# A change to a kernel

A Trainium2 kernel in raw Bass. Each change is traced through the code before it is run; then its result is given, and at the end why.

## The inputs

From the reference program:

~~~python
kernel_name = 'mk_prb_d4_jaxref_r8_c8f0d7'
~~~

The reference program's inputs, by name, type and shape:

~~~text
L0_attn_hidden_states: float32 [4, 1024, 256]
L0_attn_w_qkv: float32 [768, 256]
L0_attn_b_qkv: float32 [768]
L0_ffn_Wsh_up: float32 [2, 256, 128]
L0_ffn_Wsh_down: float32 [2, 128, 256]
L0_ffn_Wrt_up: float32 [16, 256, 128]
L0_ffn_Wrt_down: float32 [16, 128, 256]
L0_ffn_W_router: float32 [256, 16]
L1_attn_wq: float32 [256, 256]
L1_attn_wk: float32 [256, 256]
L1_attn_wv: float32 [256, 256]
L1_attn_wo: float32 [256, 256]
L1_attn_lq1: float32 [32]
L1_attn_lk1: float32 [32]
L1_attn_lq2: float32 [32]
L1_attn_lk2: float32 [32]
L1_ffn_gate_cp: float32 [2033]
L1_ffn_up_cp: float32 [2033]
L1_ffn_down_cp: float32 [2033]
L2_attn_norm1_w: float32 [256]
L2_attn_norm1_b: float32 [256]
L2_attn_norm2_w: float32 [256]
L2_attn_norm2_b: float32 [256]
L2_attn_time_decay: float32 [256]
L2_attn_time_faaaa: float32 [256]
L2_attn_Wr: float32 [256, 256]
L2_attn_Wk: float32 [256, 256]
L2_attn_Wv: float32 [256, 256]
L2_attn_Wo: float32 [256, 256]
L2_attn_time_mix_r: float32 [1, 1, 256]
L2_attn_time_mix_k: float32 [1, 1, 256]
L2_attn_time_mix_v: float32 [1, 1, 256]
L2_attn_Wcr: float32 [256, 256]
L2_attn_Wck: float32 [256, 768]
L2_attn_Wcv: float32 [768, 256]
L2_attn_cm_mix: float32 [1, 1, 256]
L2_ffn_w_gate_up: float32 [2048, 256]
L2_ffn_w_proj: float32 [256, 1024]
L3_attn_w_qkv: float32 [768, 256]
L3_attn_b_qkv: float32 [768]
L3_attn_w_out: float32 [256, 256]
L3_attn_b_out: float32 [256]
L3_ffn_gate_w: float32 [8, 256]
L3_ffn_w_up: float32 [704, 256]
L3_ffn_w_gate: float32 [704, 256]
L3_ffn_w_down: float32 [256, 704]
L3_ffn_up_A: float32 [8, 16, 256]
L3_ffn_up_B: float32 [8, 704, 16]
L3_ffn_gate_A: float32 [8, 16, 256]
L3_ffn_gate_B: float32 [8, 704, 16]
L3_ffn_down_A: float32 [8, 16, 704]
L3_ffn_down_B: float32 [8, 256, 16]
~~~

## The kernel

This version passes the check below. Parts that the changes do not touch are left out, as marked.

~~~python
import concourse.bass as bass
from concourse import mybir
from contextlib import ExitStack, contextmanager
import numpy as np
F32 = mybir.dt.float32
F16 = mybir.dt.float16
BF16 = mybir.dt.bfloat16
F32R = mybir.dt.float32r
U32 = mybir.dt.uint32
ALU = mybir.AluOpType
ACT = mybir.ActivationFunctionType
AX = mybir.AxisListType
RMAX = bass.bass_isa.ReduceOp.max
RADD = bass.bass_isa.ReduceOp.add
B, S, D = 4, 1024, 256
P = 128
H = P // 2
NT = S // P
KD = D // P
CH = 512
NC = S // CH
TC = CH // P
HD = 16
NM = 16
LN_EPS = 1e-5
RMS_EPS = 1.1920929e-07
# ... lines 27 to 32 stand in the diff
M3 = -(-H3 // P)
LAMBDA_INIT = 0.2
NSEG = 6
GROUP = 64
ARENA = 49584
QT = 256
# ... lines 39 to 44 stand in the diff
def stage(nc, *names, pool=False):
    with ExitStack() as ctx:
        sems = [ctx.enter_context(nc.semaphore(n)) for n in names]
        with nc.Block(no_gpsimd_drain=not pool) as block:
            yield (block, *sems)
        for s in sems:
            nc.sync.sem_clear(s)
        nc.all_engine_barrier(sem_only=True)
class Steps:
    def __init__(self, engine, sem):
        self.engine, self.sem, self.count = engine, sem, 0
    def __call__(self, instruction):
        self.count += 1
        instruction.then_inc(self.sem, 1)
        self.engine.wait_ge(self.sem, self.count)
# ... lines 60 to 64 left out
def tiles_of(dram):
    return dram.rearrange("b (t p) n -> p (b t) n", p=P)
def fetch_next(sp, m, src, batch):
    sp.sem_clear(m.x_in)
    for chunk_stored in m.stored:
        sp.sem_clear(chunk_stored)
    sp.dma_start(m.x[:, :, :], tiles_of(src)[:, bass.ds(batch * NT + NT, NT), :]).then_inc(m.x_in, 16)
def store_sums(sp, m, dst, batch, added):
    for t in range(0, NT, TC):
        sp.wait_ge(added, t + TC)
        sp.dma_start(tiles_of(dst)[:, bass.ds(batch * NT + t, TC), :], m.acc[:, t:t + TC, :]).then_inc(m.stored[t // TC], 16)
class Arena:
    def __init__(self, tensor, start=0):
        self.tensor, self.at = tensor, start
    def take(self, *dims, dtype=F32):
        n = int(np.prod(dims))
        words = n if dtype in (F32, F32R, U32) else -(-n // 2)
        ap = self.tensor[:, self.at:self.at + words]
        self.at += words
        assert self.at <= self.tensor.shape[1], self.at
# ... lines 85 to 103 stand in the diff
                nonlocal n
                pool.affine_select(out=out, in_=out, compare_op=compare, fill=fill, base=base, pattern=pattern,
                                   channel_multiplier=channel_multiplier).then_inc(selected, 1)
                n += 1
                pool.wait_ge(selected, n)
# ... lines 109 to 116 left out
            for last in (H - 1, P - 1):
                place(m.mask_row[:, 1, H:P], ALU.not_equal, 0.0, -last, [[0, H]])
                place(m.mask_row[:, 1, 0:H], ALU.not_equal, 1.0, -last, [[0, H]])
# ... lines 120 to 125 stand in the diff
            dve.wait_ge(selected, 1)
            dve.tensor_copy(m.ident_h[:, :], m.ident[:, :])
            dve.tensor_copy(m.ident_b[:, :], m.ident[:, :])
        @block.sync
        def _(sp):
            sp.dma_start(m.x[:, :, :], rows(io.x[0])).then_inc(m.x_in, 16)
            for c in range(NC):
                sp.dma_start(m.sums[B, c * CH:(c + 1) * CH, :], io.x[B, c * CH:(c + 1) * CH, :]).then_inc(m.stored[c], 16)
            n = 0
            for i, (cos, sin) in enumerate(((io.cos0, io.sin0), (io.cos3, io.sin3))):
# ... lines 136 to 141 stand in the diff
        @block.sync
        def _(sp):
            for i in range(0, len(early), 2):
                sp.dma_start(*early[i]).then_inc(early_in[i] if isinstance(early_in, list) else early_in, 16)
            if fetch is not None:
                sp.wait_ge(m.x_in, 16)
                sp.sem_clear(m.x_in)
                sp.dma_start(m.x[:, :, :], rows(fetch[0])).then_inc(m.x_in, 16)
            for dst, src in late[0::2]:
                sp.dma_start(dst, src).then_inc(late_in, 16)
        @block.scalar
        def _(act):
            for i in range(1, len(early), 2):
                act.dma_start(*early[i]).then_inc(early_in[i] if isinstance(early_in, list) else early_in, 16)
            for dst, src in late[1::2]:
                act.dma_start(dst, src).then_inc(late_in, 16)
class Normalisation:
    SEMAPHORES = ("src_in", "stats", "std_in", "std_done", "rstd_in", "normed", "tile_turned", "pair_stored")
    def __init__(self, m, src, dst, dst_t, sems, fetched=False, bias=None, scale_w=None, scale_b=None, after=None):
        self.m, self.src, self.dst, self.dst_t, self.fetched, self.bias = m, src, dst, dst_t, fetched, bias
        self.scale_w, self.scale_b = scale_w, scale_b
        self.after = after
        self.bank = 4 if after is None else 0
# ... lines 165 to 170 left out
    def vector(self, dve, weights=None):
# ... lines 172 to 193 left out
    def tensor(self, pe):
        for t in range(NT):
            pe.wait_ge(self.normed, t + 1)
            for k in range(KD):
                at = (2 * k + t % 2) * P
                last = pe.transpose(self.m.ps[:, self.bank + t // 2, at:at + P], self.dst[:, t, k * P:(k + 1) * P],
                                    self.m.ident[:, :])
            last.then_inc(self.turned, 1)
# ... lines 202 to 226 left out
        def _(dve):
            norm.vector(dve)
        @block.tensor
        def _(pe):
            norm.tensor(pe)
        @block.scalar
        def _(act):
            norm.scalar(act)
# ... lines 235 to 238 left out
        first = Normalisation(m, m.acc, f.xn, m.xn_t, sems[:n], fetched=True)
# ... lines 240 to 242 left out
        def _(dve):
            first.vector(dve)
            second.vector(dve)
        @block.tensor
        def _(pe):
            first.tensor(pe)
            second.tensor(pe)
        @block.scalar
        def _(act):
            first.scalar(act)
            second.scalar(act)
        @block.gpsimd
        def _(pool):
            pool.memset(f.h_t[:, :, 0:1], 0.0)
# ... lines 257 to 264 left out
    half = HD // 2
# ... lines 266 to 405 left out
class MaximumPass:
    SEMAPHORES = ("score_pair_in", "score_pair_out", "max_steps", "max_split", "max_rows_set_0", "max_rows_set_1")
    def __init__(self, m, a, sems):
        self.m, self.a, self.maps = m, a, 4
        self.pair_in, self.pair_out, self.steps, self.split_done, *self.rows_set = sems
        self.step_count = 0
        self.items, self.done = [], {}
# ... lines 413 to 423 left out
        self.banks, self.share = [], {}
    def share_out(self, slots, group):
        total = 0.0
        for key, number, banks in slots:
# ... lines 428 to 435 left out
    def tensor_item(self, pe, n):
# ... lines 437 to 441 left out
        before = [i for i in range(n) if self.banks[i] == self.banks[n]]
# ... lines 443 to 450 left out
        _, g, j, qt, c = self.items[n]
# ... lines 452 to 454 left out
        if diag:
            for i in range(2):
                for odd in range(2):
                    half = slice(H * odd, H * odd + H)
                    pe.matmul(out[:, odd, w - P + H * i:w - P + H * i + H], m.mask_row[half, i, :],
                              m.mask_col[half, i, half], start=(i == 0), stop=False, skip_group_check=True)
        for odd in range(2):
            half = slice(H * odd, H * odd + H)
# ... lines 463 to 465 left out
    def step(self, dve, instruction):
        self.step_count += 1
        instruction.then_inc(self.steps, 1)
        dve.wait_ge(self.steps, self.step_count)
    def tensor_share(self, pe, key):
        for n in self.share.get(key, ()):
            self.tensor_item(pe, n)
    def vector_share(self, dve, key):
        for n in self.share.get(key, ()):
            self.vector_item(dve, n)
    def vector_start(self, dve):
        self.step(dve, dve.memset(self.a.mp[:, :, :, :], NEG))
    def vector_item(self, dve, n):
        a, out = self.a, self.pair_banks(n)
        dve.wait_ge(self.pair_in, n + 1)
        if self.items[n][0] == "turn":
            g = self.items[n][1]
            if g >= 2:
                dve.wait_ge(self.rows_set[g % 2], 16 * self.maps * (g // 2))
# ... lines 485 to 487 left out
        _, g, j, qt, c = self.items[n]
        w = min(CH, (qt + 1) * P - c * CH)
        dve.reduce_max(a.mp[:, 2 * j:2 * j + 2, qt, c], out[:, :, 0:w], AX.X).then_inc(self.pair_out, 1)
        if n in self.done:
            dve.wait_ge(self.pair_out, n + 1)
            mt = a.mt[:, g % 2, :, :].rearrange("p t (h s) -> p h t s", s=2)
# ... lines 494 to 511 stand in the diff
    units = [(c, g, kt) for c in range(NC) for g in range(groups) for kt in range(TC * (c + 1))]
    n_units = len(units)
    last_of = [max(n for n, u in enumerate(units) if u[:2] == (c, g)) for c in range(NC) for g in range(groups)]
# ... lines 515 to 527 left out
    def on_diagonal(n):
        return units[n][2] // TC == units[n][0]
    def first_query(n):
        c, g, kt = units[n]
# ... lines 532 to 539 stand in the diff
                fetch_next(sp, m, fetch, batch)
            if store is not None:
                store_sums(sp, m, store, batch, added)
        @block.tensor
        def _(pe):
            def score(v):
# ... lines 546 to 549 left out
                if v >= 2:
                    pe.wait_ge(exped, v - 1)
                for odd in range(2):
                    half = slice(H * odd, H * odd + H)
# ... lines 554 to 573 left out
            def turn(t, half):
# ... lines 575 to 636 left out
        def _(dve):
            step = Steps(dve, steps)
            keep = m.tri[:, :].unsqueeze(1).broadcast_to([P, 2, P])
            def add(t):
                dve.wait_ge(projected, t + 1)
                dve.scalar_tensor_tensor(m.acc[:, t, :], m.ps[:, project_bank(t), D:2 * D], out_scale, m.acc[:, t, :],
                                         ALU.mult, ALU.add).then_inc(added, 1)
# ... lines 644 to 648 left out
            def give(t, half):
# ... lines 650 to 654 left out
                sums = m.ps[:, turn_bank(u), :].rearrange("p (h c) -> p h c", c=width)
# ... lines 656 to 667 left out
                else:
# ... lines 669 to 678 left out
                    dve.tensor_tensor(y, y, a.z[:, half, :], ALU.subtract).then_inc(given, 1)
# ... lines 680 to 685 left out
                    add(t)
            def keep_sums(unit):
                dve.wait_ge(summed, last_of[unit] + 1)
# ... lines 689 to 695 stand in the diff
                    if on_diagonal(n):
                        dve.wait_ge(exped, v + 1)
                        diag = a.p[:, v % ring, :, q0:q0 + P]
# ... lines 699 to 707 left out
def attention_memory(m, ar, heads, vd, groups, ring):
# ... lines 709 to 718 left out
        a.mp = ar.take(4, NT, 2)
# ... lines 720 to 722 left out
    base = ar.at
# ... lines 724 to 732 left out
    a.xn = pre.take(NT, D)
# ... lines 734 to 738 left out
    ar = Arena(data)
    f.inter = ar.take(3, CH)
    f.gate = ar.take(2, CH)
    ar = Arena(parts)
# ... lines 743 to 745 left out
def gated_ffn(nc, m, f, wg, wu, wd, rms, batch, store):
    ni = F1 // P
    units = NC * ni
    with stage(nc, "x_high", "x_low", "upped", "silued", "gated", "high", "low", "square_even", "square_odd", "summed",
# ... lines 750 to 759 left out
        def _(sp):
            store_sums(sp, m, store, batch, added)
# ... lines 762 to 894 left out
        if rms:
            @block.gpsimd
            def _(pool):
                for n in range(units):
# ... lines 899 to 908 left out
                        pool.wait_ge(square_odd, n // 2 + 1)
                    if i >= 1:
                        if i >= 2:
# ... lines 912 to 933 stand in the diff
        if part == 0:
            self.step = Steps(dve, self.steps)
            lg = m.ps[:, 1, 0:NT * E_RT].rearrange("p (t e) -> p t e", e=E_RT)
            dve.wait_ge(self.logits, 1)
            self.step(dve.reduce_max(mx, lg, AX.X))
            dve.tensor_tensor(f.prob[:, :, :], lg, spread(), ALU.subtract).then_inc(self.shifted, 1)
        step = self.step
        if part == 1:
            dve.wait_ge(self.exped, 1)
# ... lines 943 to 945 left out
            for t in range(NT):
                dve.max(f.top[:, t, :], f.prob[:, t, :]).then_inc(self.steps, 1)
            step.count += NT
        if part == 2:
            dve.wait_ge(self.steps, step.count)
            for t in range(NT):
                dve.max_index(f.idx[:, t, :], f.top[:, t, :], f.prob[:, t, :]).then_inc(self.steps, 1)
            step.count += NT
# ... lines 954 to 1050 stand in the diff
               pool=True) as \
            (block, windows_in, basis_in_0, basis_in_1, formed, steps, turned, stored, split):
        basis_in = (basis_in_0, basis_in_1)
        basis_gu = io.basis.rearrange("s (t p) n -> t p s n", p=P)
        basis_d = io.basis.rearrange("s (h p c) n -> h c p s n", p=P, c=4)
        tiles = [("gu", t) for t in range(nt)] + [("d", t) for t in range(nt)]
        units = []
        for n, (kind, t) in enumerate(tiles):
# ... lines 1059 to 1065 left out
        def _(sp):
            for i, win in enumerate((io.win_gate, io.win_up)):
                sp.dma_start(f.win[:, i, :, :], rows(win)).then_inc(windows_in, 16)
            for h in range(KD):
                sp.dma_start(f.win[:, 2, 4 * h:4 * h + 4, :],
                             io.win_down.rearrange("(h p c) s -> h p c s", p=P, c=4)[h]).then_inc(windows_in, 16)
# ... lines 1072 to 1103 left out
        def _(act):
            for i, (n, win, out) in enumerate(units):
                act.wait_ge(turned, i + 1)
                turned_w = m.ps[:, i % 2, 0:D].rearrange("p (k n) -> p k n", k=KD)
                if i >= 2:
                    act.wait_ge(split, i - 1)
                act.activation(out[0], turned_w, ACT.Copy).then_inc(stored, 1)
                act.activation(f.whole[:, i % 2, :, :], turned_w, ACT.Copy).then_inc(stored, 1)
        @block.gpsimd
        def _(pool):
            for i, (n, win, out) in enumerate(units):
                pool.wait_ge(stored, 2 * (i + 1))
                pool.tensor_tensor(out[1], f.whole[:, i % 2, :, :], out[0].bitcast(F32), ALU.subtract).then_inc(split, 1)
# ... lines 1117 to 1120 left out
        def _(sp):
            for i, src in enumerate((io.lq1, io.lk1, io.lq2, io.lk2)):
                sp.dma_start(f.lqk[:, i, :], src.partition_broadcast(P)).then_inc(lam_in, 16)
# ... lines 1124 to 1134 left out
        def _(act):
            act.wait_ge(dots, 1)
            act.activation(m.small[:, 2:4], m.small[:, 0:2], ACT.Exp).then_inc(exped, 1)
# ... lines 1138 to 1187 left out
        def _(act):
            for u in range(len(outs)):
                act.wait_ge(turned, u + 1)
                act.activation(outs[u], m.ps[:, u % 4, :].bitcast(BF16)[:, 0:4 * P].rearrange("p (i n) -> p i n", n=P),
                               ACT.Copy).then_inc(stored, 1)
# ... lines 1193 to 1195 left out
        def _(dve):
            dve.wait_ge(*weights)
            dve.tensor_scalar(w.omix[:, :, :], w.mix[:, :, :], -1.0, 1.0, ALU.mult, ALU.add)
        @block.scalar
        def _(act):
            act.wait_ge(*weights)
            act.activation(w.decay[:, :], w.td[:, :], ACT.Exp).then_inc(steps, 1)
            act.wait_ge(steps, 1)
            act.activation(w.decay[:, :], w.decay[:, :], ACT.Exp, scale=-1.0)
            act.activation(w.bonus[:, :], w.tf[:, :], ACT.Exp)
# ... lines 1206 to 1218 left out
        def _(sp):
            fetch_next(sp, m, fetch, batch)
# ... lines 1221 to 1364 left out
        def _(pool):
            pool.wait_ge(maxes, 1)
            pool.partition_all_reduce(f.red_all[:, 0:2], f.red[:, 0:2], P, RMAX).then_inc(maxes_all, 1)
            pool.wait_ge(sums, 1)
            pool.partition_all_reduce(f.red_all[:, 2:4], f.red[:, 2:4], P, RADD).then_inc(sums_all, 1)
# ... lines 1370 to 1404 left out
        units = NQ * M3
        tiles = QT // P
        slots = []
# ... lines 1408 to 1411 left out
        mp = MaximumPass(m, a, max_sems)
# ... lines 1413 to 1440 left out
                        mp.tensor_share(pe, ("first", n))
# ... lines 1442 to 1476 left out
                        mp.tensor_share(pe, ("down", q))
# ... lines 1478 to 1534 left out
            def add(q):
                mp.vector_share(dve, ("down", q))
                dve.wait_ge(downed, q + 1)
                for j in range(tiles):
                    t = q * tiles + j
                    dve.tensor_tensor(m.acc[:, t, :], m.acc[:, t, :], m.ps[:, 3, j * D:(j + 1) * D],
                                      ALU.add).then_inc(added, 1)
# ... lines 1542 to 1571 left out
        def _(sp):
            fetch_next(sp, m, fetch, batch)
            mp.sync_rows(sp)
def program(nc, io, out):
    with ExitStack() as ctx:
        def sb(name, shape, dt=F32):
            return ctx.enter_context(nc.sbuf_tensor(name, shape, dt))
        m = Memory()
        m.ps = ctx.enter_context(nc.psum_tensor("ps", [P, 8, CH], F32))
        m.x = sb("x_next", [P, NT, D])
        m.sums = nc.dram_tensor("sums", (B + 1, S, D), F32, kind="Internal").ap()
        m.x_in = ctx.enter_context(nc.semaphore("next_in"))
        m.stored = [ctx.enter_context(nc.semaphore(f"sums_stored_{c}")) for c in range(NC)]
        m.ident = sb("ident", [P, P])
        m.ident_h = sb("ident_h", [P, P], F16)
        m.ident_b = sb("ident_b", [P, P], BF16)
        m.mask_row = sb("mask_row", [P, 2, P], BF16)
# ... lines 1589 to 1594 stand in the diff
        m.sin = sb("sin", [P, 2, NT, HD])
# ... lines 1596 to 1602 stand in the diff
        early_done, late_done = 0, 0
        @contextmanager
        def place(name, words, dt=F32):
            with nc.sbuf_tensor(name, [P, words], dt) as tensor:
                yield tensor
        def start(arena):
            ar = Arena(arena)
            m.acc = ar.take(NT, D)
            m.xn_t = ar.take(KD, S)
            return ar
        with place("arena0", ARENA) as arena:
# ... lines 1614 to 1643 stand in the diff
            ar = start(arena)
            wqkv = ar.take(KD, 3 * D)
            wo = ar.take(KD, D)
            turn = (ar.take(2 * NM * HD), ar.take(2 * NM * HD))
# ... lines 1648 to 1675 left out
        rest = ARENA - fixed - split
        with place("arena2", fixed) as arena, place("weights2", split, F32R) as parts:
# ... lines 1678 to 1688 left out
            late = [(w.wr, rows(io.wr2)), (w.wk, rows(io.wk2)), (w.wv, rows(io.wv2)), (w.wo, rows(io.wo2)),
# ... lines 1690 to 1791 left out
            def _(sp):
                for chunk_stored in m.stored:
                    sp.wait_ge(chunk_stored, 16)
# ... lines 1795 to 1814 left out
def lay_out(v):
    v = {k: np.asarray(x) for k, x in v.items()}
    t = np.ascontiguousarray
    x = v["L0_attn_hidden_states"]
    o = {"x": np.concatenate([x, np.zeros_like(x[:1])])}
    h = np.arange(NM)[:, None] * 3 * HD + np.arange(HD)[None, :]
# ... lines 1821 to 1828 stand in the diff
    o["cos3"], o["sin3"] = rotation_tables(1.0, S)
    for n in "qkvo":
        o[f"w{n}1"] = t(v[f"L1_attn_w{n}"].T)
# ... lines 1832 to 1838 left out
    for n, key in (("mix_r", "time_mix_r"), ("mix_k", "time_mix_k"), ("mix_v", "time_mix_v"), ("mix_c", "cm_mix"),
                   ("td", "time_decay"), ("tf", "time_faaaa"), ("n1w", "norm1_w"), ("n1b", "norm1_b"),
                   ("n2w", "norm2_w"), ("n2b", "norm2_b")):
# ... lines 1842 to 1865 left out
def kernel(**inputs):
# ... lines 1867 to 1870 left out
    io = Memory()
    io.__dict__.update({n: nc.dram_tensor(n, a.shape, mybir.dt.from_np(a.dtype), kind="ExternalInput").ap()
# ... lines 1873 to 1877 left out
~~~

## The check

Each version is built for the chip and then run in the instruction-level simulator with its race detector on. The run must end, and the outputs must be finite and agree with the reference within bounds. A version can fail by a data race, a semaphore race, a deadlock, NaN or inf, wrong values, a read of memory that it has not written, or a refusal by the build. The simulator fills memory that was never written with NaN and refuses most reads of bytes that still belong to an earlier tile. The race detector takes semaphore waits and drains, with what follows from them, as order. Queue order serves between TensorE's matmuls and transposes, except in the row-tile case below; on another engine it does not order a compute instruction's write after an earlier compute instruction's read, whatever the distance. It also counts as data races, when nothing orders them, two engines on one PSUM bank and 32-partition quadrant, reads included; two matmuls from different row tiles of one tiling mode into one bank and quadrant; and two Pool instructions in which different Q7 cores both read or both write the same 16 partitions, the cores being counted from each operand's start partition. A wait on an engine's compute instruction covers its earlier compute instructions. Most reads of SBUF or PSUM bytes last written under another tensor's name are refused, padding included.

## Change 1, to the kernel above

~~~diff
--- before.py
+++ after.py
@@ -27,6 +27,8 @@
 NEG = -1.0e30
 KEEP = 3.0e38
 E_SH, E_RT, F0 = 2, 16, 128
+SLOT_TILES = 2 * NT + E_RT
+EXPERT = 2 * KD * F0
 F1 = 1024
 F2 = 768
 H3, E3, R3 = 704, 8, 16
@@ -39,6 +41,9 @@
 NQ = S // QT
 MIXED = M3 + 4
 M_ROW = 48
+LEAD = 2
+COMBINED = 15
+WAITING = 20
 class Memory:
     pass
 @contextmanager
@@ -85,19 +90,28 @@
         return view(ap if dtype == ap.dtype else ap.bitcast(dtype), *dims)
 def rows(dram, p=P):
     return dram.rearrange("(k p) n -> p k n", p=p)
-def setup_constants(nc, m, io):
-    with stage(nc, "cleared", "selected", "psum_cleared", "tables_in", pool=True) as (block, cleared, selected, psum_cleared, tables_in):
+def setup_constants(nc, m, f, io):
+    with stage(nc, "cleared", "selected", "psum_cleared", "tables_in", "zeroed", pool=True) as \
+            (block, cleared, selected, psum_cleared, tables_in, zeroed):
         @block.gpsimd
         def _(pool):
             pool.memset(m.ident[:, :], 0.0).then_inc(cleared, 1)
             pool.memset(m.mask_row[:, :, :], 0.0).then_inc(cleared, 1)
             pool.memset(m.mask_col[:, :, :], 0.0).then_inc(cleared, 1)
             pool.memset(m.tri[:, :], KEEP).then_inc(cleared, 1)
+            pool.memset(f.before[:, :], 1.0).then_inc(cleared, 1)
+            pool.memset(f.ones[:, :], 1.0)
+            pool.memset(f.zeros[:, :], 0.0).then_inc(zeroed, 1)
+            pool.iota(f.full_tiles[:, :, :], [[0, E_RT], [P, NT]], base=0, channel_multiplier=0,
+                      allow_small_or_imprecise_dtypes=True)
+            pool.iota(f.tile_number[:, :, :], [[1, SLOT_TILES], [0, E_RT]], base=0, channel_multiplier=0,
+                      allow_small_or_imprecise_dtypes=True)
             pool.memset(m.ones_col[:, :], 1.0)
+            pool.memset(m.ones_row[:, :], 1.0)
             pool.iota(m.iota16[:, :], [[1, 16]], base=0, channel_multiplier=0, allow_small_or_imprecise_dtypes=True)
             pool.iota(m.iota_x[:, :], [[1, E3], [0, R3]], base=0, channel_multiplier=0,
                       allow_small_or_imprecise_dtypes=True)
-            pool.wait_ge(cleared, 4)
+            pool.wait_ge(cleared, 5)
             pool.affine_select(out=m.ident[:, :], in_=m.ident[:, :], compare_op=ALU.not_equal, fill=1.0,
                                base=0, pattern=[[-1, P]], channel_multiplier=1).then_inc(selected, 1)
             def place(out, compare, fill, base, pattern, channel_multiplier=1):
@@ -120,6 +134,8 @@
                 place(m.mask_col[:, 1, :], ALU.not_equal, NEG, -last, [[0, P]])
             pool.affine_select(out=m.tri[:, :], in_=m.tri[:, :], compare_op=ALU.is_ge, fill=0.0,
                                base=0, pattern=[[1, P]], channel_multiplier=-1).then_inc(selected, 1)
+            pool.affine_select(out=f.before[:, :], in_=f.before[:, :], compare_op=ALU.is_ge, fill=0.0,
+                               base=-1, pattern=[[1, P]], channel_multiplier=-1).then_inc(selected, 1)
         @block.vector
         def _(dve):
             dve.memset(m.ps[:, :, :], 0.0).then_inc(psum_cleared, 1)
@@ -136,6 +152,9 @@
                 sp.dma_start(m.cos[:, i, :, :], rows(cos)).then_inc(tables_in, 16)
                 sp.dma_start(m.sin[:, i, :, :], rows(sin)).then_inc(tables_in, 16)
                 n += 2
+            sp.wait_ge(zeroed, 1)
+            sp.dma_start(m.slots_x.rearrange("(i p) d -> p i d", p=P),
+                         f.zeros[:, :].unsqueeze(1).broadcast_to([P, SLOT_TILES, D])).then_inc(m.slots_zeroed, 16)
             sp.wait_ge(tables_in, 16 * n)
 def load_weights(nc, m, early, early_in, late=(), late_in=None, fetch=None):
     with stage(nc) as (block,):
@@ -494,18 +513,23 @@
             self.step(dve, dve.tensor_reduce(a.mf[:, :, :], a.mp[:, :, :, :], AX.X, ALU.max, negate=True))
             self.step(dve, dve.tensor_copy(mt[:, :, :, 0], a.mf[:, :, :]))
             dve.tensor_tensor(mt[:, :, :, 1], a.mf[:, :, :], mt[:, :, :, 0], ALU.subtract).then_inc(self.split_done, 1)
-    def sync_rows(self, sp):
-        for n, item in enumerate(self.items):
-            if item[0] == "turn":
-                g = item[1]
+    def sync_share(self, sp, key):
+        for n in self.share.get(key, ()):
+            if self.items[n][0] == "turn":
+                g = self.items[n][1]
                 sp.wait_ge(self.pair_out, n + 1)
                 for h in range(self.maps):
                     r0 = M_ROW + 64 * (h % 2)
                     sp.dma_start(self.a.q[r0:r0 + 2, (g * self.maps + h) // 2, :],
                                  self.a.mrow[2 * h:2 * h + 2, g % 2, :]).then_inc(self.rows_set[g % 2], 16)
+    def sync_end(self, sp):
         for rows_set in self.rows_set:
             sp.wait_ge(rows_set, 16 * NM // 2)
-def attention(nc, m, a, maps, width, wout, out_scale, batch, fetch=None, store=None):
+    def sync_rows(self, sp):
+        for key in self.share:
+            self.sync_share(sp, key)
+        self.sync_end(sp)
+def attention(nc, m, a, maps, width, wout, out_scale, batch, fetch=None, store=None, routed=None):
     groups, pairs = NM // maps, maps // 2
     ring = a.p.shape[1]
     lag = 2
@@ -532,8 +556,18 @@
         return max(kt * P, c * CH) - c * CH
     diagonals = [sum(on_diagonal(i) for i in range(n)) for n in range(n_units + 1)]
     with stage(nc, "scored", "exped", "masked", "summed", "evac", "turned", "steps", "given", "y_turned", "y_stored",
-               "projected", "added") as \
+               "projected", "added", pool=routed is not None) as \
             (block, scored, exped, masked, summed, evac, turned, steps, given, y_turned, y_stored, projected, added):
+        if routed is not None:
+            @block.gpsimd
+            def _(pool):
+                for made_stored in m.made_stored:
+                    pool.wait_ge(made_stored, 16 * SLOT_TILES // 8)
+                for t in range(NT):
+                    for r in range(2):
+                        pool.indirect_dma_start(routed.back[:, r, t, :], None, m.slots_y[:, :],
+                                                bass.IndirectOffsetOnAxis(routed.slot[:, r, t:t + 1], 0)
+                                                ).then_inc(m.combined_in, 16)
         @block.sync
         def _(sp):
             if fetch is not None:
@@ -689,7 +723,15 @@
                 if unit >= places:
                     dve.wait_ge(turned, halves * TC)
                 dve.tensor_copy(a.o[:, unit % places, :], m.ps[:, unit % 2, :]).then_inc(evac, 1)
+            def combine(t):
+                for r in range(2):
+                    step(dve.scalar_tensor_tensor(m.acc[:, t, :], routed.back[:, r, t, :], routed.top[:, t, r:r + 1],
+                                                  m.acc[:, t, :], ALU.mult, ALU.add))
             for block in range(n_blocks + lag):
+                if routed is not None and block == COMBINED:
+                    dve.wait_ge(m.combined_in, 16 * 2 * NT)
+                if routed is not None and 0 <= block - COMBINED < NT:
+                    combine(block - COMBINED)
                 for v in range(2 * block, 2 * block + 2) if block < n_blocks else ():
                     n = v // pairs
                     q0 = first_query(n)
@@ -912,22 +954,38 @@
                             pool.wait_ge(summed, adds(n - 1))
                         pool.tensor_tensor(f.acc[:, c, :], f.acc[:, c, :], f.sq[:, n % 2, :], ALU.add).then_inc(summed, 1)
 class Routing:
-    SEMAPHORES = ("logits", "route_steps", "shifted", "exped")
-    PARTS = 4
+    SEMAPHORES = ("logits", "route_steps", "shifted", "exped", "chosen", "ranked", "tiles_known", "placed")
+    PARTS = 5
     def __init__(self, m, f, w_router, sems):
         self.m, self.f, self.w_router = m, f, w_router
-        self.logits, self.steps, self.shifted, self.exped = sems
-    def tensor(self, pe):
+        (self.logits, self.steps, self.shifted, self.exped, self.chosen, self.ranked, self.tiles_known,
+         self.placed) = sems
+    def tensor_logits(self, pe):
         m = self.m
         for t in range(NT):
             for k in range(KD):
                 last = pe.matmul(m.ps[:, 1, t * E_RT:(t + 1) * E_RT], m.xn_t[:, k, t * P:(t + 1) * P],
                                  self.w_router[:, k, :], start=(k == 0), stop=(k == KD - 1))
         last.then_inc(self.logits, 1)
+    def tensor_ranks(self, pe, bank):
+        m, f = self.m, self.f
+        self.bank = bank
+        pe.wait_ge(self.chosen, 1)
+        flat = f.chosen[:, :, :].rearrange("p t e -> p (t e)")
+        pe.matmul(m.ps[:, bank, 0:NT * E_RT], f.before[:, :], flat, start=True, stop=False, skip_group_check=True)
+        for t in range(NT - 1):
+            later = NT - 1 - t
+            pe.matmul(m.ps[:, bank, (t + 1) * E_RT:NT * E_RT].rearrange("p (t e) -> p t e", e=E_RT), f.ones[:, :],
+                      f.chosen[:, t, :].unsqueeze(1).broadcast_to([P, later, E_RT]), start=False,
+                      stop=(t == NT - 2), skip_group_check=True)
+        for t in range(NT):
+            last = pe.matmul(m.ps[:, bank, NT * E_RT:(NT + 1) * E_RT], f.ones[:, :], f.chosen[:, t, :],
+                             start=(t == 0), stop=(t == NT - 1), skip_group_check=True)
+        last.then_inc(self.ranked, 1)
     def scalar(self, act):
         act.wait_ge(self.shifted, 1)
         act.activation(self.f.prob[:, :, :], self.f.prob[:, :, :], ACT.Exp).then_inc(self.exped, 1)
-    def vector(self, dve, part):
+    def vector(self, dve, part, bank=None):
         m, f = self.m, self.f
         mx = m.small[:, 0:NT]
         spread = lambda: mx.unsqueeze(2).broadcast_to([P, NT, E_RT])
@@ -954,97 +1012,231 @@
             dve.wait_ge(self.steps, step.count)
             step(dve.tensor_copy(f.idxf[:, :, :], f.idx[:, :, :]))
         if part == 3:
-            for t in range(NT):
-                for r, out in enumerate((f.gate_w, f.prob)):
-                    dve.tensor_scalar(out[:, t, :], m.iota16[:, :], f.idxf[:, t, r:r + 1], f.top[:, t, r:r + 1],
-                                      ALU.is_equal, ALU.mult).then_inc(self.steps, 1)
-            step.count += 2 * NT
+            numbers = m.iota16[:, :].unsqueeze(1).broadcast_to([P, NT, E_RT])
+            for r in range(2):
+                dve.tensor_tensor(f.one_hot[:, r, :, :], numbers,
+                                  f.idxf[:, :, r:r + 1].broadcast_to([P, NT, E_RT]), ALU.is_equal).then_inc(self.steps, 1)
+            step.count += 2
             dve.wait_ge(self.steps, step.count)
-            step(dve.tensor_tensor(f.gate_w[:, :, :], f.gate_w[:, :, :], f.prob[:, :, :], ALU.add))
-def experts(nc, m, f, a, w_router, wup, wdown, weights, batch, fetch):
-    ne = E_SH + E_RT
-    units = NC * ne
+            dve.tensor_tensor(f.chosen[:, :, :], f.one_hot[:, 0, :, :], f.one_hot[:, 1, :, :],
+                              ALU.add).then_inc(self.chosen, 1)
+        if part == 4:
+            counts = m.ps[:, bank, NT * E_RT:(NT + 1) * E_RT]
+            ranks = m.ps[:, bank, 0:NT * E_RT].rearrange("p (t e) -> p t e", e=E_RT)
+            need, upto, first = (f.few[:, i, :] for i in range(3))
+            dve.wait_ge(self.ranked, 1)
+            step(dve.tensor_tensor(f.over[:, :, :], counts.unsqueeze(2).broadcast_to([P, E_RT, NT]),
+                                   f.full_tiles[:, :, :], ALU.is_gt))
+            step(dve.tensor_reduce(need, f.over[:, :, :], AX.X, ALU.add))
+            step(dve.tensor_tensor_scan(upto, m.ones_row[:, 0:E_RT], need, 0.0, ALU.mult, ALU.add))
+            step(dve.tensor_tensor(first, upto, need, ALU.subtract))
+            step(dve.scalar_tensor_tensor(f.place[:, :, :], first.unsqueeze(1).broadcast_to([P, NT, E_RT]), float(P),
+                                          ranks, ALU.mult, ALU.add))
+            for r in range(2):
+                dve.tensor_tensor(f.one_hot[:, r, :, :], f.one_hot[:, r, :, :], f.place[:, :, :],
+                                  ALU.mult).then_inc(self.steps, 1)
+            step.count += 2
+            dve.wait_ge(self.steps, step.count)
+            step(dve.tensor_reduce(f.pos[:, :, :], f.one_hot[:, :, :, :], AX.X, ALU.add))
+            dve.tensor_copy(f.slot[:, :, :], f.pos[:, :, :]).then_inc(self.placed, 1)
+            step(dve.tensor_tensor(f.ended[:, :, :], f.tile_number[:, :, :],
+                                   upto.unsqueeze(1).broadcast_to([P, SLOT_TILES, E_RT]), ALU.is_ge))
+            step(dve.tensor_reduce(f.tile_of[:, :], f.ended[:, :, :], AX.X, ALU.add))
+            step(dve.tensor_scalar(f.tile_of[:, :], f.tile_of[:, :], float(E_RT - 1), float(E_SH), ALU.min, ALU.add))
+            dve.tensor_copy(f.tile_weights[:, :], f.tile_of[:, :]).then_inc(self.tiles_known, 1)
+def experts(nc, m, f, a, w_router, w_all, w_dram, weights, batch, fetch):
+    pairs = SLOT_TILES // 2
+    groups = pairs // 2
     n_max = len(MaximumPass.SEMAPHORES)
-    with stage(nc, "upped", "gelued", "downed", "added", *MaximumPass.SEMAPHORES, *Routing.SEMAPHORES) as \
-            (block, upped, gelued, downed, added, *sems):
+    with stage(nc, "upped", "gelued", "downed", "added", "scattered", "slots_in_0", "slots_in_1", "slots_in_2",
+               "slots_in_3", "weights_in_0", "weights_in_1", "weights_in_2", "weights_in_3", "turned", "turn_kept", "tile_upped", "tile_gelued", "tile_downed", "kept",
+               *MaximumPass.SEMAPHORES, *Routing.SEMAPHORES, pool=True) as \
+            (block, upped, gelued, downed, added, scattered, slots_in_0, slots_in_1, slots_in_2, slots_in_3,
+             weights_in_0, weights_in_1, weights_in_2, weights_in_3, turned,
+             turn_kept, tile_upped, tile_gelued, tile_downed, kept, *sems):
+        weights_in = (weights_in_0, weights_in_1, weights_in_2, weights_in_3)
+        slots_in = (slots_in_0, slots_in_1, slots_in_2, slots_in_3)
         mp = MaximumPass(m, a, sems[:n_max])
         routing = Routing(m, f, w_router, sems[n_max:])
-        lightly = Routing.PARTS
-        per_step = len(mp.items) / (units - lightly)
-        mp.share_out([((n, i), per_step / 2, (4, 6)) for n in range(lightly, units) for i in range(2)], 2)
-        def product(n, j):
+        ahead = [(("route", i), LEAD, (4, 6)) for i in range(Routing.PARTS)] + [(("scatter",), WAITING, (4, 6))]
+        rest = len(mp.items) - LEAD * Routing.PARTS - WAITING
+        mp.share_out(ahead + [(("tiles", i), rest / (pairs + 2), (4, 6)) for i in range(pairs + 2)], 2)
+        def product(j):
             return m.ps[:, 2 + j // 2, (j % 2) * D:(j % 2 + 1) * D]
+        def slots_of(dram, g):
+            return dram[g * 4 * P:(g + 1) * 4 * P, :].rearrange("(i p) d -> p i d", p=P)
         @block.tensor
         def _(pe):
-            def down(n, j):
-                c, e = divmod(n, ne)
-                if j == 0:
-                    pe.wait_ge(gelued, n + 1)
-                u = n * TC + j
-                if j % 2 == 0 and n >= 1:
-                    pe.wait_ge(added, u - TC + 2)
-                last = pe.matmul(product(n, j), f.mid[:, n % 3, j * P:(j + 1) * P], wdown[:, e, :],
-                                 start=True, stop=True)
-                if j % 2 == 1:
+            def up(c, e):
+                if c >= 1:
+                    pe.wait_ge(gelued, E_SH * (c - 1) + e + 1)
+                elif e == 1:
+                    pe.wait_ge(routing.shifted, 1)
+                for k in range(KD):
+                    last = pe.matmul(m.ps[:, e, :], w_all[:, e * EXPERT + k * F0:e * EXPERT + (k + 1) * F0],
+                                     m.xn_t[:, k, c * CH:(c + 1) * CH], start=(k == 0), stop=(k == KD - 1))
+                last.then_inc(upped, 1)
+            def down(c):
+                pe.wait_ge(gelued, E_SH * (c + 1))
+                for j in range(TC):
+                    if j % 2 == 0 and c >= 1:
+                        pe.wait_ge(added, TC * (c - 1) + j + 2)
+                    for e in range(E_SH):
+                        last = pe.matmul(product(j), f.mid[:, E_SH * c + e, j * P:(j + 1) * P],
+                                         w_all[:, e * EXPERT + KD * F0:(e + 1) * EXPERT], start=(e == 0),
+                                         stop=(e == E_SH - 1))
                     last.then_inc(downed, 1)
-            routing.tensor(pe)
+            def tile_turn(i):
+                g = i // 2
+                pe.wait_ge(slots_in[g % 4], 16 * (g // 4 + 1))
+                if i >= 1:
+                    pe.wait_ge(turn_kept, i)
+                for half in range(2):
+                    for k in range(KD):
+                        last = pe.transpose(m.ps[:, 0, (2 * k + half) * P:(2 * k + half + 1) * P],
+                                            f.slots[:, g % 4, 2 * (i % 2) + half, k * P:(k + 1) * P], m.ident[:, :])
+                last.then_inc(turned, 1)
+            def tile_up_products(i):
+                pe.wait_ge(weights_in[i % 4], 32 * (i // 4 + 1))
+                pe.wait_ge(turn_kept, i + 1)
+                if i >= 1:
+                    pe.wait_ge(tile_gelued, i)
+                for half in range(2):
+                    for k in range(KD):
+                        last = pe.matmul(m.ps[:, 1, half * P:(half + 1) * P], f.w_tile[:, i % 4, half, k * F0:(k + 1) * F0],
+                                         f.slots_t[:, i % 2, k, half * P:(half + 1) * P], start=(k == 0),
+                                         stop=(k == KD - 1))
+                last.then_inc(tile_upped, 1)
+            def tile_down(i):
+                pe.wait_ge(tile_gelued, i + 1)
+                if i >= 2:
+                    pe.wait_ge(kept, i - 1)
+                for half in range(2):
+                    last = pe.matmul(m.ps[:, 2 + i % 2, half * D:(half + 1) * D], f.tile_mid[:, i % 2, half * P:(half + 1) * P],
+                                     f.w_tile[:, i % 4, half, KD * F0:EXPERT], start=True, stop=True)
+                last.then_inc(tile_downed, 1)
+            routing.tensor_logits(pe)
             pe.wait_ge(*weights)
-            for n in range(units + 1):
-                if n < units:
-                    c, e = divmod(n, ne)
-                    if n == 1:
-                        pe.wait_ge(routing.shifted, 1)
-                    if n >= 2:
-                        pe.wait_ge(gelued, n - 1)
-                    for k in range(KD):
-                        last = pe.matmul(m.ps[:, n % 2, :], wup[:, e, k, :], m.xn_t[:, k, c * CH:(c + 1) * CH],
-                                         start=(k == 0), stop=(k == KD - 1))
-                    last.then_inc(upped, 1)
-                    mp.tensor_share(pe, (n, 0))
-                for j in range(TC):
-                    if j == TC // 2:
-                        mp.tensor_share(pe, (n, 1))
-                    if n >= 1:
-                        down(n - 1, j)
+            up(0, 0)
+            mp.tensor_share(pe, ("route", 0))
+            up(0, 1)
+            mp.tensor_share(pe, ("route", 1))
+            up(1, 0)
+            up(1, 1)
+            down(0)
+            mp.tensor_share(pe, ("route", 2))
+            down(1)
+            mp.tensor_share(pe, ("route", 3))
+            routing.tensor_ranks(pe, 0)
+            mp.tensor_share(pe, ("route", 4))
+            mp.tensor_share(pe, ("scatter",))
+            pe.wait_ge(added, NT)
+            for i in range(pairs + 2):
+                if i < pairs:
+                    tile_turn(i)
+                if 1 <= i <= pairs:
+                    tile_up_products(i - 1)
+                mp.tensor_share(pe, ("tiles", i))
+                if i >= 2:
+                    tile_down(i - 2)
         @block.scalar
         def _(act):
-            for n in range(units):
-                act.wait_ge(upped, n + 1)
-                if n >= 3:
-                    act.wait_ge(downed, TC // 2 * (n - 2))
-                act.activation(f.mid[:, n % 3, :], m.ps[:, n % 2, :], ACT.Gelu).then_inc(gelued, 1)
-                if n == 0:
-                    routing.scalar(act)
+            def gelu(c, e):
+                act.wait_ge(upped, E_SH * c + e + 1)
+                act.activation(f.mid[:, E_SH * c + e, :], m.ps[:, e, :], ACT.Gelu).then_inc(gelued, 1)
+            gelu(0, 0)
+            routing.scalar(act)
+            gelu(0, 1)
+            gelu(1, 0)
+            gelu(1, 1)
+            for i in range(pairs + 2):
+                if i < pairs:
+                    act.wait_ge(turned, i + 1)
+                    if i >= 2:
+                        act.wait_ge(tile_upped, i - 1)
+                    act.activation(f.slots_t[:, i % 2, :, :], m.ps[:, 0, :].rearrange("p (k n) -> p k n", k=KD),
+                                   ACT.Copy).then_inc(turn_kept, 1)
+                if 1 <= i <= pairs:
+                    act.wait_ge(tile_upped, i)
+                    if i >= 3:
+                        act.wait_ge(tile_downed, i - 2)
+                    act.activation(f.tile_mid[:, (i - 1) % 2, :], m.ps[:, 1, 0:2 * P],
+                                   ACT.Gelu).then_inc(tile_gelued, 1)
+                if i >= 2:
+                    n = i - 2
+                    g = n // 2
+                    act.wait_ge(tile_downed, n + 1)
+                    if g >= 2 and n % 2 == 0:
+                        act.wait_ge(m.made_stored[g % 2], 16 * (g // 2))
+                    act.activation(f.made[:, g % 2, 2 * (n % 2):2 * (n % 2) + 2, :].rearrange("p i d -> p (i d)"),
+                                   m.ps[:, 2 + n % 2, :], ACT.Copy).then_inc(kept, 1)
         @block.vector
         def _(dve):
-            def add(n, j):
-                c, e = divmod(n, ne)
-                u = n * TC + j
-                t = c * TC + j
-                dve.wait_ge(downed, u // 2 + 1)
-                if e >= 1:
-                    dve.wait_ge(added, u - TC + 1)
-                out = product(n, j)
-                if e < E_SH:
-                    dve.tensor_tensor(m.acc[:, t, :], out, m.acc[:, t, :], ALU.add).then_inc(added, 1)
-                else:
-                    dve.scalar_tensor_tensor(m.acc[:, t, :], out, f.gate_w[:, t, e - E_SH:e - E_SH + 1],
-                                             m.acc[:, t, :], ALU.mult, ALU.add).then_inc(added, 1)
+            def add(c):
+                for j in range(TC):
+                    t = c * TC + j
+                    dve.wait_ge(downed, 2 * (t // 2) + 2)
+                    dve.tensor_tensor(m.acc[:, t, :], product(j), m.acc[:, t, :], ALU.add).then_inc(added, 1)
             mp.vector_start(dve)
             routing.vector(dve, 0)
-            for n in range(units + 1):
-                if 1 <= n < Routing.PARTS:
-                    routing.vector(dve, n)
-                mp.vector_share(dve, (n, 0))
-                for j in range(TC):
-                    if j == TC // 2:
-                        mp.vector_share(dve, (n, 1))
-                    if n >= 1:
-                        add(n - 1, j)
+            mp.vector_share(dve, ("route", 0))
+            routing.vector(dve, 1)
+            mp.vector_share(dve, ("route", 1))
+            routing.vector(dve, 2)
+            add(0)
+            mp.vector_share(dve, ("route", 2))
+            routing.vector(dve, 3)
+            add(1)
+            mp.vector_share(dve, ("route", 3))
+            routing.vector(dve, 4, 0)
+            mp.vector_share(dve, ("route", 4))
+            mp.vector_share(dve, ("scatter",))
+            for i in range(pairs + 2):
+                mp.vector_share(dve, ("tiles", i))
+        @block.gpsimd
+        def _(pool):
+            pool.wait_ge(m.slots_zeroed, 16)
+            pool.wait_ge(routing.placed, 1)
+            for r in range(2):
+                for t in range(NT):
+                    pool.indirect_dma_start(m.slots_x[:, :], bass.IndirectOffsetOnAxis(f.slot[:, r, t:t + 1], 0),
+                                            a.xn[:, t, :], None).then_inc(scattered, 16)
         @block.sync
         def _(sp):
+            def fetch_slots(g):
+                sp.dma_start(f.slots[:, g % 4, :, :], slots_of(m.slots_x, g)).then_inc(slots_in[g % 4], 16)
+            def fetch_weights(i):
+                for half in range(2):
+                    e = sp.value_load(f.tile_weights[0:1, 2 * i + half:2 * i + half + 1], min_val=E_SH,
+                                      max_val=E_SH + E_RT - 1)
+                    sp.dma_start(f.w_tile[:, i % 4, half, :],
+                                 w_dram[bass.ds(e, 1), :, :].rearrange("a p n -> p (a n)")).then_inc(weights_in[i % 4], 16)
             fetch_next(sp, m, fetch, batch)
-            mp.sync_rows(sp)
+            for made_stored in m.made_stored:
+                sp.sem_clear(made_stored)
+            sp.sem_clear(m.combined_in)
+            for part in range(Routing.PARTS):
+                mp.sync_share(sp, ("route", part))
+            sp.wait_ge(routing.tiles_known, 1)
+            for i in range(4):
+                fetch_weights(i)
+            mp.sync_share(sp, ("scatter",))
+            sp.wait_ge(scattered, 16 * 2 * NT)
+            for g in range(4):
+                fetch_slots(g)
+            for i in range(pairs + 2):
+                if i % 2 == 1 and i // 2 + 4 < groups:
+                    sp.wait_ge(turned, i + 1)
+                    fetch_slots(i // 2 + 4)
+                if i >= 2 and i + 2 < pairs:
+                    sp.wait_ge(tile_downed, i - 1)
+                    fetch_weights(i + 2)
+                mp.sync_share(sp, ("tiles", i))
+                if i >= 3 and i % 2 == 1:
+                    g = (i - 2) // 2
+                    sp.wait_ge(kept, 2 * (g + 1))
+                    sp.dma_start(slots_of(m.slots_y, g), f.made[:, g % 2, :, :]).then_inc(m.made_stored[g % 2], 16)
+            mp.sync_end(sp)
 def spline_weights(nc, m, f, io, wg, wu, wd):
     nt = F1 // P
     with stage(nc, "windows_in", "basis_in_0", "basis_in_1", "formed", "steps", "turned", "stored", "split",
@@ -1589,6 +1781,7 @@
         m.mask_col = sb("mask_col", [P, 2, P], BF16)
         m.tri = sb("tri", [P, P], BF16)
         m.ones_col = sb("ones_col", [P, 1])
+        m.ones_row = sb("ones_row", [P, E_RT])
         m.iota16 = sb("iota16", [P, E_RT])
         m.iota_x = sb("iota_x", [P, P])
         m.cos = sb("cos", [P, 2, NT, HD])
@@ -1596,7 +1789,11 @@
         m.small = sb("small", [P, 8 * NM])
         m.norm = sb("norm", [P, 2, 11 * NT])
         m.lam = sb("lam", [P, 1])
-        setup_constants(nc, m, io)
+        m.slots_x = nc.dram_tensor("slots_x", (SLOT_TILES * P, D), F32, kind="Internal").ap()
+        m.slots_y = nc.dram_tensor("slots_y", (SLOT_TILES * P, D), F32, kind="Internal").ap()
+        m.slots_zeroed = ctx.enter_context(nc.semaphore("slots_zeroed"))
+        m.made_stored = [ctx.enter_context(nc.semaphore(f"made_stored_{i}")) for i in range(2)]
+        m.combined_in = ctx.enter_context(nc.semaphore("combined_in"))
         late_in = ctx.enter_context(nc.semaphore("late_in"))
         early_in = ctx.enter_context(nc.semaphore("early_in"))
         raw_in = [ctx.enter_context(nc.semaphore(f"raw_in_{i}")) for i in range(3)]
@@ -1614,30 +1811,51 @@
             ar = start(arena)
             wqkv = ar.take(KD, 3 * D)
             bqkv = ar.take(3 * D)
-            wup = ar.take(E_SH + E_RT, KD, F0)
-            wdown = ar.take(E_SH + E_RT, D)
+            f = Memory()
+            w_all = ar.take(E_SH * EXPERT)
+            f.w_tile = ar.take(4, 2, EXPERT)
             wroute = ar.take(KD, E_RT)
+            f.before = ar.take(P, dtype=BF16)
+            f.ones = ar.take(P, dtype=BF16)
+            f.full_tiles = ar.take(E_RT, NT)
+            f.tile_number = ar.take(SLOT_TILES, E_RT)
+            f.top = ar.take(NT, 8)
+            f.slot = ar.take(2, NT, dtype=U32)
+            f.back = ar.take(2, NT, D)
+            f.zeros = f.back[:, 0, 0, :]
+            xn = ar.take(NT, D)
+            setup_constants(nc, m, f, io)
             early = [(wqkv, rows(io.w_qkv0)), (bqkv, io.b_qkv0.partition_broadcast(P)), (wroute, rows(io.w_router0))]
-            late = [*[(wup[:, :, k, :], io.w_up0[:, k * P:(k + 1) * P, :].rearrange("e p n -> p e n"))
-                      for k in range(KD)],
-                    (wdown, io.w_down0.rearrange("e p n -> p e n"))]
+            late = [(w_all.rearrange("p (e n) -> p e n", n=EXPERT), io.w_experts0[0:E_SH].rearrange("e p n -> p e n"))]
             load_weights(nc, m, early, early_in, late, late_in)
             early_done += 16 * len(early)
             late_done += 16 * len(late)
-            base = ar.at
             a = attention_memory(m, ar, NM, HD, NM // 4, 8)
-            f = Memory()
+            a.xn = xn
             ar = Arena(arena, a.free)
             f.prob = ar.take(NT, E_RT)
-            f.gate_w = ar.take(NT, E_RT)
-            f.top = ar.take(NT, 8)
             f.idx = ar.take(NT, 8, dtype=U32)
             f.idxf = ar.take(NT, 8)
-            f.mid = ar.take(3, CH)
+            f.one_hot = ar.take(2, NT, E_RT)
+            f.chosen = ar.take(NT, E_RT, dtype=BF16)
+            f.few = ar.take(3, E_RT)
+            f.over = ar.take(E_RT, NT)
+            f.place = ar.take(NT, E_RT)
+            f.pos = ar.take(2, NT)
+            f.ended = ar.take(SLOT_TILES, E_RT)
+            f.tile_of = ar.take(SLOT_TILES)
+            f.tile_weights = ar.take(SLOT_TILES, dtype=U32)
+            at = ar.at
+            f.mid = ar.take(E_SH * NC, CH)
+            ar = Arena(arena, at)
+            f.slots = ar.take(4, 4, D)
+            f.slots_t = ar.take(2, KD, 2 * P)
+            f.tile_mid = ar.take(2, 2 * P)
+            f.made = ar.take(2, 4, D)
             with nc.Fori(0, B) as b:
                 attention_operands(nc, m, a, None, wqkv, bqkv, 0, False, NM, HD, (early_in, early_done))
-                experts(nc, m, f, a, wroute, wup, wdown, (late_in, late_done), b, io.x)
-                attention(nc, m, a, 4, 32, None, 1.0, b, store=m.sums)
+                experts(nc, m, f, a, wroute, w_all, io.w_experts0, (late_in, late_done), b, io.x)
+                attention(nc, m, a, 4, 32, None, 1.0, b, store=m.sums, routed=f)
         fixed, split = 2 * NT * D + 3 * KD * D + KD * D + 4 * NM * HD, 6 * KD * F1
         rest = ARENA - fixed - split
         with place("arena1", fixed) as arena, place("weight_parts1", split, F32R) as parts:
@@ -1821,8 +2039,9 @@
     order = np.concatenate([(h + j * HD).ravel() for j in range(3)])
     o["w_qkv0"] = t(v["L0_attn_w_qkv"][order].T)
     o["b_qkv0"] = t(v["L0_attn_b_qkv"][order])
-    o["w_up0"] = np.concatenate([v["L0_ffn_Wsh_up"], v["L0_ffn_Wrt_up"]])
-    o["w_down0"] = np.concatenate([v["L0_ffn_Wsh_down"], v["L0_ffn_Wrt_down"]])
+    ups = np.concatenate([v["L0_ffn_Wsh_up"], v["L0_ffn_Wrt_up"]]).reshape(E_SH + E_RT, KD, P, F0)
+    downs = np.concatenate([v["L0_ffn_Wsh_down"], v["L0_ffn_Wrt_down"]])
+    o["w_experts0"] = np.concatenate([ups[:, 0], ups[:, 1], downs], axis=2)
     o["w_router0"] = v["L0_ffn_W_router"]
     o["cos0"], o["sin0"] = rotation_tables(1.0, S)
     o["cos1"], o["sin1"] = (np.tile(np.repeat(x, 2, axis=0).ravel(), 2) for x in rotation_tables(-1.0, NM // 2))
~~~

### Trace

1. Hunks in order.
 - Constants: `SLOT_TILES`=2·8+16=32, `EXPERT`=2·2·128=512, `LEAD`, `COMBINED`=15, `WAITING`=20.
 - `setup_constants`: new `f.before`, `f.ones`, `f.zeros`, `f.full_tiles`, `f.tile_number`, `m.ones_row`; `cleared` goes from 4 to 5; a DMA zeroes `slots_x`.
 - `MaximumPass`: `sync_rows` splits into `sync_share` and `sync_end`.
 - `attention`: Pool gathers into `routed.back`; DVE `combine`.
 - `Routing`: parts 3 and 4, `tensor_ranks` in bank 0, four new semaphores.
 - `experts`: rewritten; banks 0 to 3, with (4,6) for the maxima.
 - Memory, program and `lay_out`: `w_all`, `w_tile`, `back`, `xn`, DRAM slots, `w_experts0`.

2. Setup. Five memsets increment `cleared` (ident, mask_row, mask_col, tri, before), and `wait_ge(cleared, 5)` matches. The select on `before` keeps 1 where −1+j−p≥0, so p<j: strictly earlier rows. `zeroed` covers `f.zeros` before the SP DMA. That DMA is not awaited in setup, and `f.zeros` aliases `f.back`. Can a gather overwrite it first? Pool runs `wait_ge(m.slots_zeroed, 16)` in `experts`, before any `attention` gather, so no.

3. SBUF: arena 198336 bytes, `x_next` 8192. The small tensors are ident 512, ident_h 256, ident_b 256, masks 1024, tri 256, ones_col 32 padded, ones_row 64, iota16 64, iota_x 512, cos and sin 2048, small 512, norm 704, lam 32, together 6272. The sum is 212800. The Trainium skill's SBUF page leaves about 208 KiB (212992) after the descriptor scratch, so it fits narrowly. Inside the arena, words before `attention_memory` are 4096+1536+768+1024+4096+32+64+64+128+512+64+16+4096+2048=18544, where 15648 stood before. The tail from `a.free` is 1472+4096+1024+512+2048=9152. `attention_memory` is mostly left out, so the arena total cannot be formed.

4. Shared experts. `up(0,1)` writes bank 1 after `shifted`, which follows the DVE read of the logits. `up(1,0)` waits for `gelued` 1, `up(1,1)` for 2. `down(0)` waits for `gelued` 2 and makes four `downed`; `add` waits 2,2,4,4, then 6,6,8,8, so a bank pair is finished before DVE reads it. `down(1)` waits for `added` 2 then 4, releasing banks 2 and 3. DVE reaches `add(0)` before share ("route",2), so PE meets no cycle there.

5. Ranks. Bank 0 was last read by `gelu(1,0)`; `down(1)` waited for `gelued` 4, which closes that. One start matmul, then t=0..6 accumulate into later tiles, stopping at t=6. The counts' start flag clears bits across bank 0, but the rank group is finished and its data stays. DVE still reads bank 0 in part 4 after `added` reached 8; may `tile_turn(0)` write too soon? It waits for `slots_in[0]`, issued after `scattered`, issued after `placed`, which is later than the PSUM reads on DVE. Ordered.

6. Routing arithmetic. `need` counts t with count>128t, which is the ceiling. The scan with ones gives a running sum and `first` subtracts `need`. Slots are unique, and at most 31 tiles are needed out of 32. Each dependent DVE operation has a `step` or a wait. Part 4 overwrites `one_hot`, read by the `chosen` sum without a step; `wait_ge(self.ranked, 1)` follows PE's wait on `chosen`, so that write is ordered. PSUM operands appear once per instruction. `tile_of` is clamped to 15 and shifted by 2, so `value_load` stays within 2..17.

7. Scatter. `xn` sits outside `a.free` and holds natural-layout rows beside `m.xn_t`. All of `slots_x` was zeroed first, so padding rows are finite; later batches leave old finite rows that no gather reads. Sixteen DMAs sum to 256, and SP waits for all of it. `f.slots` overlays `f.mid`; `down(1)` precedes `ranked`, which leads to `placed`, `scattered` and the fetch.

8. Tile pipeline: 16 pairs, 8 groups.
 - PE trip i does turn i, up i−1, down i−2; ACT follows the same order.
 - Turn i waits for `turn_kept` i (bank 0 read). Up i waits for `turn_kept` i+1 and `tile_gelued` i. Down i waits for `kept` i−1, so bank 2+i%2 is free.
 - ACT overwrites `slots_t[i%2]` after `tile_upped` i−1, meaning pair i−2. `tile_mid` waits for `tile_downed` i−2, meaning pair i−3.
 - SP at i=1 waits for `turned` 2, then fetches group 4 into slot 0; the last is i=7 with group 7.
 - Weights: at i=2 `tile_downed` 1 allows pair 4 into slot 0; at i=13 pair 15.
 - Stores: i=3 waits for `kept` 2, i=17 for 16. ACT at group 2 waits for `made_stored[0]` 16, stored at SP trip 3, before ACT trip 6.
 - Each `made_stored` ends at 64, and 16·32//8 is 64.

9. Deadlock through the shares? A `turn` with g≥2 needs rows copied for g−2, 46 to 50 items earlier. SP sends those in an earlier share, whose blocking waits (`turned` and `tile_downed` among them) are met by work already passed. `sync_end` waits for 128, equal to two groups of four DMAs. The bodies of `share_out` and `tensor_item` are partly left out.

10. Semaphore reuse. SP clears `made_stored` and `combined_in` at the start of `experts`; the prior waits on Pool and DVE lie behind the stage's barrier. ACT's first wait on `made_stored` follows SP work done after the clear. Weight slots take two DMAs, 32 per round, never two rounds at once.

11. Combine. Units: 4 groups × (4+8)=48, times two pairs is 96, hence 48 blocks of two. Tiles 0..7 combine at blocks 15..22. Could `store_sums` take tile 3 before its combine? Chunk 0 ends at unit 15, block 15; its sums lag by two, then the turn precedes the addition of tile 3 in `give`, while `combine(3)` opens block 18. The exact blocks of these additions are left out; chunk 1's come near block 48. Each combine is stepped, so a later addition reads settled data. The gather waits for both `made_stored` values, and DVE waits for 256.

12. Layout: `ups[:,0]`, `ups[:,1]`, `downs` joined on axis 2 give 128+128+256=512, matching the slices `k*F0` and `KD*F0:EXPERT`. Pair i's halves match tile 2i+half in slots, weights and `made`.

13. Nothing printed breaks. The riskiest new access is the overlay of `f.slots` on `f.mid`, with bank 0 reused beside it; `sp.wait_ge(scattered, 16 * 2 * NT)` closes both. Left over are the arena total, the combine position against unseen adds, and 32 `value_load` calls in one loop body. The forecast is that it will pass.

Verdict before the run: it passes the check (chance of passing: 72 in 100).

### Result

The version failed with a data race.

~~~text
RaceCondition: Single-core race (core 0)
WRITE(arena0) without proper synchronization with prior op READ(arena0) that updates made_stored_0 to 64, but this WRITE only waited on made_stored_0 >= 48. The prior op is SDMA packets on HWDGE queue of SP (qSPDynamicHW) engines 0,1,2,3,4,5,6,7,8,9,10,11,12,13,14,15 (#70 on engine 0).
Prior Instruction I-2638 :  SP DMACopy wait:S[kept]>=14 out=[dt.float32@slots_y_set+786432:[[256, 128], [32768, 4], [1, 256]]] in=[dt.float32@arena0_set+41552:[[49584, 128], [256, 4], [1, 256]]] queue=qSPDynamicHW mode=Copy oob_is_err=True cce_op=AluOpType.bypass single_packet=False ant_dge_precooked=True  update:S[made_stored_0]+=16
Current Instruction I-3397 : ACT Activation wait:S[scored]>=7 out=[dt.float32@arena0_set+40976:[[49584, 128], [512, 2], [1, 128]]] in=[dt.float32@ps_set+2432:[[4096, 128], [512, 2], [1, 128]], 0, 0.25, 0] func=ActivationFunctionType.Exp  update:S[exped]++1
~~~

## Trying a fix

The earlier READ is I-2638, SP's store into `slots_y`: its `kept` >= 14 makes it group 6, reading `f.made[:, 0]` from word 41552. I-3397 is ACT's Exp in `attention`, whose second run of 128 words is 41488 to 41615, so 64 words overlap. ACT's last wait on `made_stored_0` was for group 6 in `experts`, 16·(6//2) = 48; this store raises it to 64. SP leaves the stage after issuing the store, and the barrier orders engines, not a DMA still in flight. The change placed `f.made` in the `a.free` tail, yet only Pool waits for 64, to start gathers, which orders nothing for ACT. Group 7 on `made_stored_1` has the same gap. SP has to await both totals before the barrier, covering every later writer on any engine. The scatters, tile fetches and `combined_in` already have final waits.

~~~diff
--- before.py
+++ after.py
@@ -1237,4 +1237,6 @@
                     sp.wait_ge(kept, 2 * (g + 1))
                     sp.dma_start(slots_of(m.slots_y, g), f.made[:, g % 2, :, :]).then_inc(m.made_stored[g % 2], 16)
+            for made_stored in m.made_stored:
+                sp.wait_ge(made_stored, 16 * groups // 2)
             mp.sync_end(sp)
 def spline_weights(nc, m, f, io, wg, wu, wd):
~~~

With 8 groups each semaphore receives four stores, so the awaited 16·8//2 = 64 is exactly its final value and cannot hang. The stage barrier then carries both reads' completion to ACT and every other engine. Pool's later waits still hold, because the clears come only at the next `experts`. What remains is behind the first message: the gathers, and `combine` against adds and `store_sums` whose block positions are left out. That keeps the forecast below certainty. Chance of passing: 77 in 100.

The patched version failed with a semaphore race.

~~~text
SemaphoreRace: Pool (I-2663) drains, which waits for semaphore $142 scattered to reach 512, the software DGE's count for the DMAs it queued on it, but the semaphore is at 256 after being decremented or cleared without a dma_reset: on hardware Pool is still waiting (dma_reset the semaphore before clearing it).
~~~

### A second try, on top of the first

The data race no longer shows, and a fault it probably hid appears: Pool's drain on leaving `experts`. The Pool block queues 2·8 = 16 scatters there, adding 16 each, hence 256 a batch. After the first batch `stage` lets SP zero `scattered`, but the software DGE keeps its own count. In the second it expects 512 while the semaphore holds 256. The waits are right; what the clear omits is the `dma_reset` that the message names. `combined_in` has the same slip: 16 gathers a batch, cleared by SP in `experts`, drained in `attention`. A repair must have Pool reset each count before clearing it, after the drain and after all waiters. For `scattered` that is the stage's exit, for `combined_in` the start of the next `experts`. `made_stored` is fed by SP's queue and needs none.

~~~diff
--- before.py
+++ after.py
@@ -47,12 +47,18 @@
 class Memory:
     pass
+def reset_queued(pool, sem):
+    pool.dma_reset(range(sem.num, sem.num + 1))
+    pool.sem_clear(sem)
 @contextmanager
-def stage(nc, *names, pool=False):
+def stage(nc, *names, pool=False, queued=()):
     with ExitStack() as ctx:
         sems = [ctx.enter_context(nc.semaphore(n)) for n in names]
         with nc.Block(no_gpsimd_drain=not pool) as block:
             yield (block, *sems)
-        for s in sems:
-            nc.sync.sem_clear(s)
+        for name, s in zip(names, sems):
+            if name in queued:
+                reset_queued(nc.gpsimd, s)
+            else:
+                nc.sync.sem_clear(s)
         nc.all_engine_barrier(sem_only=True)
 class Steps:
@@ -1051,5 +1057,5 @@
     with stage(nc, "upped", "gelued", "downed", "added", "scattered", "slots_in_0", "slots_in_1", "slots_in_2",
                "slots_in_3", "weights_in_0", "weights_in_1", "weights_in_2", "weights_in_3", "turned", "turn_kept", "tile_upped", "tile_gelued", "tile_downed", "kept",
-               *MaximumPass.SEMAPHORES, *Routing.SEMAPHORES, pool=True) as \
+               *MaximumPass.SEMAPHORES, *Routing.SEMAPHORES, pool=True, queued=("scattered",)) as \
             (block, upped, gelued, downed, added, scattered, slots_in_0, slots_in_1, slots_in_2, slots_in_3,
              weights_in_0, weights_in_1, weights_in_2, weights_in_3, turned,
@@ -1196,4 +1202,5 @@
         @block.gpsimd
         def _(pool):
+            reset_queued(pool, m.combined_in)
             pool.wait_ge(m.slots_zeroed, 16)
             pool.wait_ge(routing.placed, 1)
@@ -1215,5 +1222,4 @@
             for made_stored in m.made_stored:
                 sp.sem_clear(made_stored)
-            sp.sem_clear(m.combined_in)
             for part in range(Routing.PARTS):
                 mp.sync_share(sp, ("route", part))
~~~

Each batch then starts both software counts and both semaphores at zero, so the drains expect 256 and find 256. Pool keeps reset and clear in its own order, and the closing barrier puts the clear of `scattered` ahead of the next use. `dma_reset` takes a `range`, here one semaphore long; the attribute `num` that forms it stands on no printed line and is the main build risk. Later faults around `combine` also remain possible. Chance of passing: 66 in 100.

The patched version passed the check.

The pass confirms that the awaited stores end the data race and that resetting the software counts ends the semaphore race, though the patched version was not run on a chip. It cures both and keeps the whole change. Given up is the overlap of the last two `slots_y` stores with the stage's exit. Pool's own waits on `made_stored` are now redundant. The `combined_in` reset was not tested apart from the one for `scattered`.

## Why change 1 failed

The DMA page of the Trainium skill gives the first rule: only the full completion count tells that a DMA's data has landed. For a DMA on SP's queue, an engine barrier alone therefore does not stand in for a wait on that count. Before the change `experts` ended in `mp.sync_rows`, whose last waits covered each DMA that the stage had issued on the arena.

The second rule is the one in the tool's message: a semaphore that counts software-DGE DMAs, and on which Pool queues more of them after a clear, has to be reset on Pool with `dma_reset` before it is cleared, or a later drain expects the running total. Before the change the printed Pool code of this loop queued no DMA, so a plain `sem_clear` was enough.

On a chip the unawaited store could put Exp results into `slots_y`; how often is not run.

The trace in hindsight. Step 13 went wrong, and steps 8 and 10, true in what they state, stopped short. Step 8 counted the stores ("i=17 for 16") and step 10 the clears, but neither asked who waits for the final 64 before the bytes are reused. Step 7 tested one overlay, `f.slots` on `f.mid`, inside the stage; step 13 then called that overlay the riskiest access and said "Nothing printed breaks". The life of `f.made` beyond the stage was never visited.

The printed code gave the hint: the change takes `f.top`, `f.slot` and `f.back` ahead of `attention_memory`, because `attention` reads them, while `f.made` goes behind `a.free` with its last two stores pending.

Step 11 noted Pool's wait for both values; it protects `slots_y` for the gathers, not `f.made` against ACT.

The second fault was missed as well. Step 10 weighed the clears against the waits, not against the count that Pool's drain keeps. The hint was `pool=True` together with `indirect_dma_start` inside `nc.Fori(0, B)`: the first batch comes out even, and the second does not.

To carry over. Where a change lets a DMA's completion wait move into a later stage, check that the DMA's SBUF source, not only its destination, stays untouched by every engine of that stage until the wait, especially if the source lies in a reused arena region. Where a loop clears a semaphore that Pool's DMAs increment, check that its software count is reset too.
